# A change to a kernel

A Trainium2 kernel in raw Bass. Each change is traced through the code before it is run; then its result is given, and at the end why.

## The inputs

From the reference program:

~~~python
kernel_name = 'mk_prb_d1_jaxref_r8_00d929'
~~~

The reference program's inputs, by name, type and shape:

~~~text
L0_attn_x: float32 [32, 256, 128]
L0_attn_Wq: float32 [128, 128]
L0_attn_bq: float32 [128]
L0_attn_Wk: float32 [128, 128]
L0_attn_bk: float32 [128]
L0_attn_Wv: float32 [128, 128]
L0_attn_bv: float32 [128]
L0_attn_Wm: float32 [128, 128]
L0_attn_bm: float32 [128]
L0_ffn_w_ln1: float32 [128]
L0_ffn_Wq: float32 [128, 1024]
L0_ffn_Wkva: float32 [128, 48]
L0_ffn_Wkvb: float32 [16, 512]
L0_ffn_Wo: float32 [1024, 128]
L0_ffn_w_ln2: float32 [128]
L0_ffn_Wgate: float32 [128, 8]
L0_ffn_expert_bias: float32 [8]
L0_ffn_Wg: float32 [8, 128, 64]
L0_ffn_Wu: float32 [8, 128, 64]
L0_ffn_Wd: float32 [8, 64, 128]
L0_ffn_sWg: float32 [1, 128, 64]
L0_ffn_sWu: float32 [1, 128, 64]
L0_ffn_sWd: float32 [1, 64, 128]
~~~

## The kernel

This version passes the check below. Parts that the changes do not touch are left out, as marked.

~~~python
from contextlib import ExitStack
import numpy as np
import concourse.bass as bass
from concourse import mybir
F32 = mybir.dt.float32
F32R = mybir.dt.float32r
BF16 = mybir.dt.bfloat16
ALU = mybir.AluOpType
ACT = mybir.ActivationFunctionType
AX = mybir.AxisListType
H = 16
D = 128
S = 256
EPS = 1e-5
BIG = -1e30
WIDE = [(0, 0), (0, 2), (0, 4), (0, 6), (1, 4), (1, 6)]
UNITS = [(kt, qt, 8 * hh) for hh in range(2) for kt, qt in ((0, 0), (0, 1), (1, 1))]
class Seen:
    def __init__(self, e):
        self.e, self.had = e, {}
    def wait_ge(self, sem, value):
        if self.had.get(id(sem), 0) < value:
            self.had[id(sem)] = value
            self.e.wait_ge(sem, value)
def bc(ap, n):
    return ap.unsqueeze(1).broadcast_to([ap.shape[0], n, ap.shape[1]])
def bl(ap, n):
    return ap.unsqueeze(len(ap.shape)).broadcast_to([*ap.shape, n])
def build(nc, I, out, NB):
    with ExitStack() as ctx:
        def sb(name, shape, dt=F32):
            return ctx.enter_context(nc.sbuf_tensor(name, shape, dt))
        def sem(name):
            return ctx.enter_context(nc.semaphore(name))
        MX = ctx.enter_context(nc.psum_tensor("psm", [128, 2, 512], F32))
        EX = ctx.enter_context(nc.psum_tensor("pse", [128, 2, 512], F32))
        PV = ctx.enter_context(nc.psum_tensor("psv", [128, 512], F32))
        MISC = [ctx.enter_context(nc.psum_tensor(f"ps{i}", [128, 512], F32)) for i in range(3)]
        xs = sb("xs", [128, 12, 128])
        qsA = [sb(f"qsA{i}", [98, H, S], BF16) for i in range(2)]
        ksA = [sb(f"ksA{i}", [98, H, S], BF16) for i in range(2)]
        qsB = [sb(f"qsB{i}", [128, H, S], F32R) for i in range(2)]
        ks1 = [sb(f"ks1{i}", [98, S], F32R) for i in range(2)]
        ksm = sb("ksm", [128, 4, 128], F32R)
        same = sb("same", [32, S], F32R)
        ks2 = [sb(f"ks2{i}", [98, S], F32R) for i in range(2)]
        vA = [sb(f"vA{i}", [128, 2, H, 9]) for i in range(3)]
        vB = [sb(f"vB{i}", [128, 2, 17]) for i in range(3)]
        PTs = sb("PT", [128, 4, 2, 512])
        PT = [PTs[:, i] for i in range(4)]
        R0 = [sb(f"R0{i}", [128, H, 8]) for i in range(2)]
        R1 = [sb(f"R1{i}", [128, H, 4]) for i in range(2)]
        negm = [sb(f"negm{i}", [128, 32]) for i in range(2)]
        cA = sb("cA", [128, 2, 32], BF16)
        cB = sb("cB", [128, 2, 32], F32R)
        ident = sb("ident", [128, 128])
        identb = sb("identb", [128, 128], BF16)
        maskb = sb("maskb", [128, 128], BF16)
        cs4 = sb("cs4", [128, 3, S])
        kcs = sb("kcs", [96, 2, S])
        wqk = sb("wqk", [128, 2, 256], F32R)
        wvA = sb("wvA", [128, 2, 128], F32R)
        wmA = sb("wmA", [128, 128])
        cols = sb("cols", [128, 5])
        crow = sb("crow", [128, 128])
        wqx = sb("wqx", [128, 2, 768], F32R)
        wkk = sb("wkk", [128, 2, 192], F32R)
        wvo = sb("wvo", [128, 2, 128])
        gw = sb("gw", [128, 8])
        gb = sb("gb", [128, 8])
        pri = sb("pri", [128, 8])
        wgs = sb("wgs", [128, 2, 640], F32R)
        wus = sb("wus", [128, 2, 512], F32R)
        wds = sb("wds", [128, 5, 128])
        selr = sb("selr", [128, 4, 128], F32R)
        half = sb("half", [128, 16])
        xs2 = sb("xs2", [128, 2, 512], F32R)
        xn = [sb(f"xn{i}", [128, 2, 128]) for i in range(4)]
        h1 = sb("h1", [128, 2, 128])
        pA = sb("pA", [128, 3, 2, S], BF16)
        tc_ = sb("tc_", [128, 2, 2, S])
        ts_ = sb("ts_", [128, 2, 2, S])
        fA, rA = ts_[:, 0], ts_[:, 1]
        pB = sb("pB", [128, 2, 3, 2, S], F32R)
        kt_ = sb("kt_", [96, 2, S])
        OT = [sb(f"OT{i}", [128, 512]) for i in range(2)]
        rden = [sb(f"rden{i}", [128, 16]) for i in range(2)]
        AT = sb("AT", [128, 2, 128])
        BT = sb("BT", [128, 2, 256])
        aT = sb("aT", [128, 768])
        x2T = aT[:, 0:512]
        yy = sb("yy", [128, 4, 128])
        zz = [sb(f"zz{i}", [128, 4, 128]) for i in range(2)]
        x2 = sb("x2", [128, 512], F32R)
        x2lo = sb("x2lo", [128, 512], F32R)
        hT = sb("hT", [128, 5, 512])
        th = [sb(f"th{i}", [128, 512]) for i in range(2)]
        cbs = [sb(f"cbs{i}", [128, 512]) for i in range(2)]
        st = sb("st", [128, 8, 6])
        mv = sb("mv", [128, 8, 2])
        sm = sb("sm", [128, 8, 16])
        rt = sb("rt", [128, 12, 4, 8])
        rs = sb("rs", [128, 12, 4])
        ct2 = sb("ct2", [128, 512], F32R)
        chi = sb("chi", [128, 4, 8], F32R)
        sq, dT = th[0], th[1]
        scrA = [nc.dram_tensor(f"scrA{i}", (3, 2, 128, S), BF16).ap() for i in range(2)]
        scrB = [nc.dram_tensor(f"scrB{i}", (12, 128, S), F32).ap() for i in range(2)]
        d_x = [sem(f"d_x{i}") for i in range(3)]
        d_w = [sem(f"d_w{i}") for i in range(4)]
        d_aw, d_ar = ([sem(f"d_a{n}{i}") for i in range(2)] for n in "wr")
        d_a0 = sem("d_a0")
        d_bw = [sem(f"d_bw{i}") for i in range(2)]
        d_br = [[sem(f"d_br{i}{j}") for j in range(2)] for i in range(2)]
        d_mk = sem("d_mk")
        d_c = [sem(f"d_c{i}") for i in range(2)]
        d_o = [sem(f"d_o{i}") for i in range(2)]
        s_mx, s_mr, s_ex, s_pt, s_pv, s_ot = (sem(n) for n in ("s_mx", "s_mr", "s_ex", "s_pt", "s_pv", "s_ot"))
        s_sd = sem("s_sd")
        s_full, s_free = ([sem(f"s_{n}{i}") for i in range(3)] for n in ("full", "free"))
        s_rm, s_cc = sem("s_rm"), sem("s_cc")
        s_st1, s_pw1, s_st2, s_pw2, s_xn, s_xt = (sem(n) for n in ("s_st1", "s_pw1", "s_st2", "s_pw2", "s_xn", "s_xt"))
        s_pa0, s_ra, s_pa1, s_pa2 = (sem(n) for n in ("s_pa0", "s_ra", "s_pa1", "s_pa2"))
        s_pb0, s_tr, s_pb1, s_pb2, s_kt, s_ks, s_km, s_mk = (sem(n) for n in ("s_pb0", "s_tr", "s_pb1", "s_pb2", "s_kt", "s_ks", "s_km", "s_mk"))
        s_y, s_z, s_sq, s_ms, s_x2, s_xl = (sem(n) for n in ("s_y", "s_z", "s_sq", "s_ms", "s_x2", "s_xl"))
        s_dd, s_ee, s_cm, s_th, s_h = (sem(n) for n in ("s_dd", "s_ee", "s_cm", "s_th", "s_h"))
        s_half, s_zq, s_zk, s_k1, s_ksi, s_wa, s_wn, s_wb, s_sa, s_sb = (
            sem(n) for n in ("s_half", "s_zq", "s_zk", "s_k1", "s_ksi", "s_wa", "s_wn", "s_wb", "s_sa", "s_sb"))
        s_bv = sem("s_bv")
        s_v, s_g = sem("s_v"), sem("s_g")
        raw = hT[:, 0].rearrange("p (g c) -> p g c", g=4)
        raw2 = BT[:, 0].rearrange("p (g r) -> p g r", g=4)
        raw3 = PTs[:, 2, 0].rearrange("p (g c) -> p g c", g=4)
        selw = OT[1][0:16].rearrange("p (f m) -> p f m", f=4)
        stage = pB[:].rearrange("p u k a t -> p (u k a t)").bitcast(F32)
        sqk, sx, skk = stage[:, 0:256], stage[:, 256:768], stage[:, 768:960]
        w1, w2 = cols[:, 2:3], cols[:, 3:4]
        TH = (0, 1, 3, 4, 2)
        WQK, WIDB, WX, WKK, WN, WMASK, WV = range(1, 8)
        WGU, WSEL, WD, WGW = 3, 4, 5, 6
        use, turns, ends = {}, [0] * 3, [(-99, 0)] * 3
        def claim(w, now, hold, *task):
            i = ends.index(min(ends))
            assert ends[i][0] <= now, task
            ends[i] = now + hold, len(use)
            use[task] = i, turns[i]
            if turns[i]:
                w.wait_ge(s_free[i], turns[i])
            turns[i] += 1
            return MISC[i], s_full[i]
        def arrived(w, *task):
            i, n = use[task]
            w.wait_ge(s_full[i], n + 1)
            return MISC[i], s_free[i]
        def released(w, *task):
            i, n = use[task]
            w.wait_ge(s_free[i], n + 1)
        def unit(br, b, u):
            return 12 * b + 6 * br + u
        def seeds(g):
            return 2 * (g // 3) + g % 3 // 2
        block = ctx.enter_context(nc.Block())
        @block.tensor
        def _(e):
            w = Seen(e)
            now = 0
            def mm(o, l, r, start, stop):
                return e.matmul(o, l, r, start=start, stop=stop, skip_group_check=True)
            def mm3(o, l, r, start, stop):
                mm(o, l[0], r[0], start, False)
                mm(o, l[0], r[1], False, False)
                return mm(o, l[1], r[0], False, stop)
            def mask(bk, i, start):
                w.wait_ge(s_wa, WMASK)
                return mm(bk[:, i].rearrange("p (h q) -> p h q", h=4), identb[:], bc(maskb[:], 4), start, True)
            def scores(br, b, bk, u, i, K, start):
                s = b % 2
                kt, qt, h0 = UNITS[u]
                keys, queries = slice(128 * kt, 128 * kt + 128), slice(128 * qt, 128 * qt + 128)
                if br == 0:
                    for j in range(4):
                        h = h0 + 4 * i + j
                        t = mm(bk[:, i, 128 * j:128 * j + 128], ksA[s][0:K, h, keys], qsA[s][0:K, h, queries], start and j == 0, True)
                else:
                    o = bk[:, i].rearrange("p (h q) -> p h q", h=4)
                    r = qsB[s][0:K, h0 + 4 * i:h0 + 4 * i + 4, queries]
                    mm(o, ks1[s][0:K, keys], r, start, False)
                    t = mm(o, ks2[s][0:K, keys], r, False, True)
                return t
            def wide_scores(b, u, i):
                s, (kt, q0) = b % 2, WIDE[u]
                keys, queries = slice(128 * kt, 128 * kt + 128), slice(32 * (q0 + i), 32 * (q0 + i) + 32)
                o = MX[:, i].rearrange("p (h q) -> p h q", h=H)
                if kt == q0 // 4:
                    mm(o, ksm[:, (q0 + i) % 4], qsB[s][:, :, queries], True, False)
                else:
                    mm(o, ks1[s][0:96, keys], qsB[s][0:96, :, queries], True, False)
                return mm(o, ks2[s][0:96, keys], qsB[s][0:96, :, queries], False, True)
            def max_unit(br, b, u):
                g = unit(br, b, u)
                if g >= 1:
# ... lines 202 to 213 stand in the diff
                        w.wait_ge(s_km, 2 * b + 1 + u // 4)
                if br == 1:
                    for i in range(2):
                        t = wide_scores(b, u, i)
                else:
                    for i in range(2):
                        t = scores(br, b, MX, u, i, 96, True)
                    if UNITS[u][0] == UNITS[u][1]:
                        for i in range(2):
                            t = mask(MX, i, False)
                t.then_inc(s_mx, 1)
            def exp_unit(br, b, u):
                g = unit(br, b, u)
                if g == 0:
                    for i in range(2):
                        mask(EX, i, True)
                else:
                    w.wait_ge(s_pt, g)
                w.wait_ge(d_c[br], 32 * (b + 1))
                diagonal = UNITS[u][0] == UNITS[u][1]
                for i in range(2):
                    if diagonal and g:
                        w.wait_ge(s_sd, 2 * seeds(g) - 1 + i)
                    t = scores(br, b, EX, u, i, 98, not diagonal)
                t.then_inc(s_ex, 1)
            def pv_half(br, b, hh):
                n = 4 * b + 2 * br + hh
                w.wait_ge(s_pt, 3 * n + 3)
                released(w, ("v", "k2")[br], b)
                w.wait_ge(s_sa, 1)
                if n:
                    w.wait_ge(s_ot, n)
                for u in range(3 * hh, 3 * hh + 3):
                    kt, qt, h0 = UNITS[u]
                    for i in range(8):
                        a, j = divmod(i, 4)
                        v = vA[b % 3][:, kt, h0 + i, :] if br == 0 else vB[b % 3][:, kt, :]
                        c = 256 * a + 128 * qt
                        t = mm(PV[32 * j:32 * j + (9, 17)[br], c:c + 128], v,
                               PT[unit(br, b, u) % 4][:, a, 128 * j:128 * j + 128], u == 3 * hh and a == 0, True)
                t.then_inc(s_pv, 1)
            def join_max(br, b):
                bk, f = claim(w, now, 0, "join", br, b)
                w.wait_ge(s_rm, 2 * b + br + 1)
                e.transpose(bk[:, 0:128], R0[br][:].rearrange("p h q -> p (h q)"), ident[:]).then_inc(f, 1)
            def norm(br, b, hh):
                n = 4 * b + 2 * br + hh
                bk, f = claim(w, now, 0, "norm", br, b, hh)
                w.wait_ge(s_ot, n + 1)
                for qt in range(2):
                    for a in range(2):
                        c = 256 * qt + 128 * a
                        t = e.transpose(bk[:, c:c + 128], OT[n % 2][:, 256 * a + 128 * qt:256 * a + 128 * qt + 128], ident[:])
                t.then_inc(f, 1)
            def prep_x(b):
                bk, f = claim(w, now, 0, "x", b)
                w.wait_ge(s_xn, b + 1)
                w.wait_ge(d_w[0], 64)
                for i in range(2):
                    e.transpose(bk[:, 128 * i:128 * i + 128], xn[b % 4][:, i, :], ident[:])
                for i in range(2):
                    t = e.transpose(bk[:, 256 + 128 * i:384 + 128 * i], h1[:, i, :], ident[:])
                t.then_inc(f, 1)
# ... lines 277 to 423 left out
            for c in range(-1, NB + 3):
# ... lines 425 to 428 left out
                moe, done = 0 <= p < NB // 2, 1 <= p <= NB // 2
                for k in range(12):
# ... lines 431 to 482 left out
                    if k == 0:
                        if body:
                            join_max(1, c)
                        if even and done:
                            moe_d(p - 1, (1,))
                    if k == 1 and even and done:
                        moe_d(p - 1, (2, 3))
                    if k == 2:
                        if soon:
                            prep_qk(n2)
                        if even and done:
# ... lines 494 to 506 left out
                        if soon:
                            prep_rope(n2, 1)
                        if even and moe:
                            moe_x(p)
                        if odd and moe:
                            moe_sel(p, 1)
                        if body:
                            norm(0, c, 1)
                    if k == 8:
                        if even and moe:
                            moe_gate(p)
                        if odd and moe:
                            moe_u(p, 2)
                    if k == 10:
                        if moe:
                            moe_u(p, (0, 3)[odd])
                        if body:
                            norm(1, c, 0)
                    if k == 11:
                        if even and moe:
                            moe_u(p, 1)
                        if odd and moe:
                            moe_d(p, (4, 0))
        @block.vector
        def _(e):
            w = Seen(e)
            own = [0]
            def step(i):
                own[0] += 1
                i.then_inc(s_v, 1)
            def after():
                w.wait_ge(s_v, own[0])
            def stats(b):
                c, o = slice(2 * (b % 6), 2 * (b % 6) + 2), 2 * (b % 4)
                w.wait_ge(d_x[b // 2 % 3], 16 * (b // 6 + 1))
                for i in range(2):
                    step(e.bn_stats(st[:, o + i, :], xs[:, 2 * (b % 6) + i, :]))
                    after()
                    step(e.bn_aggr(mv[:, o + i, :], st[:, o + i, :]))
                after()
                step(e.tensor_copy(sm[:, 6, c], mv[:, o:o + 2, 0]))
                e.tensor_scalar(sm[:, 0, c], mv[:, o:o + 2, 1], EPS, None, ALU.add).then_inc(s_st1, 1)
            def stats2(b):
                c, o = slice(2 * (b % 6), 2 * (b % 6) + 2), 2 * (b % 4)
                w.wait_ge(s_pw1, b + 1)
                step(e.tensor_tensor(sm[:, 2, c], sm[:, 1, c], sm[:, 1, c], ALU.mult))
                after()
                step(e.tensor_tensor(sm[:, 3, c], sm[:, 2, c], mv[:, o:o + 2, 1], ALU.mult))
                after()
                e.tensor_scalar(sm[:, 7, c], sm[:, 3, c], EPS, None, ALU.add).then_inc(s_st2, 1)
            def prep_n(b):
                c = slice(2 * (b % 6), 2 * (b % 6) + 2)
                w.wait_ge(s_pw2, 1)
                step(e.tensor_tensor(sm[:, 5, c], sm[:, 1, c], sm[:, 4, c], ALU.mult))
                after()
                for i in range(2):
                    j = 2 * (b % 6) + i
                    e.tensor_scalar(xn[b % 4][:, i, :], xs[:, j, :], sm[:, 6, j:j + 1], sm[:, 1, j:j + 1], ALU.subtract, ALU.mult)
                    t = e.tensor_scalar(h1[:, i, :], xs[:, j, :], sm[:, 6, j:j + 1], sm[:, 5, j:j + 1], ALU.subtract, ALU.mult)
                t.then_inc(s_xn, 1)
            def prep_xlo(b):
                bk, f = arrived(w, "x", b)
                w.wait_ge(s_xt, b + 1)
                e.tensor_tensor(xs2[:, 1], bk[:], xs2[:, 0].bitcast(F32), ALU.subtract).then_inc(f, 1)
            def prep_a0(b):
                released(w, "qk", b)
                if b >= 1:
                    w.wait_ge(d_aw[(b - 1) % 2], 16 * ((b - 1) // 2 + 1))
                e.tensor_copy(pA[:, 0], fA[:]).then_inc(s_pa0, 1)
            def prep_a1(b):
                w.wait_ge(s_ra, b + 1)
                e.tensor_copy(pA[:, 1], rA[:]).then_inc(s_pa1, 1)
            def prep_blo(b):
                bk, f = arrived(w, "np", b)
                w.wait_ge(s_pb0, b + 1)
                e.tensor_tensor(pB[:, 1, 0], bk[:].rearrange("p (a t) -> p a t", a=2), pB[:, 0, 0].bitcast(F32), ALU.subtract).then_inc(f, 1)
            def prep_rope(b, a):
                bk, f = arrived(w, "rope", a, b)
                bk3 = bk[:].rearrange("p (a t) -> p a t", a=2)
                w.wait_ge(d_w[2], 48)
                w.wait_ge(s_pa2, b + 1)
                if b >= 1:
                    w.wait_ge(s_pb2, b)
                e.tensor_tensor(tc_[:, a], bk3, bc(cs4[:, 0], 2), ALU.mult)
                e.tensor_tensor(ts_[:, a, 1], bk3[:, 0, :], cs4[:, 1, :], ALU.mult)
                e.tensor_tensor(ts_[:, a, 0], bk3[:, 1, :], cs4[:, 2, :], ALU.mult).then_inc(f, 1)
            def prep_v(b):
                bk, f = arrived(w, "v", b)
                if b >= 3:
                    w.wait_ge(s_pv, 4 * (b - 2))
                v = bk[:].rearrange("p (i u h d) -> p i h d u", i=2, u=2, h=H)
                e.tensor_reduce(vA[b % 3][:, :, :, 0:8], v, AX.X, ALU.add).then_inc(f, 1)
            def prep_k2(b):
                bk, f = arrived(w, "k2", b)
                if b >= 3:
                    w.wait_ge(s_pv, 4 * (b - 2))
                e.tensor_copy(vB[b % 3][:, :, 0:16], bk[:, 0:32].rearrange("p (a r) -> p a r", a=2)).then_inc(f, 1)
            def prep_kk(b):
                bk, f = arrived(w, "kk", b)
                w.wait_ge(d_w[2], 48)
                if b >= 1:
                    arrived(w, "k2", b - 1)
                    w.wait_ge(s_ks, b)
                e.tensor_tensor(kt_[:, 0:2], bk[0:96, :].rearrange("p (a t) -> p a t", a=2), kcs[:], ALU.mult).then_inc(f, 1)
                released(w, "kk", b)
                e.tensor_tensor(kt_[:, 0], kt_[:, 0], kt_[:, 1], ALU.add).then_inc(s_kt, 1)
            def prep_ks(b):
                s = b % 2
                w.wait_ge(s_kt, b + 1)
                if b >= 2:
                    w.wait_ge(s_ex, unit(1, b - 2, 5) + 1)
                w.wait_ge(s_ksi, s + 1)
                step(e.tensor_copy(ks1[s][0:96, :], kt_[:, 0]))
                after()
                e.tensor_tensor(ks2[s][0:96, :], kt_[:, 0], ks1[s][0:96, :].bitcast(F32), ALU.subtract).then_inc(s_ks, 1)
            def max_unit(br, b, u):
                g = unit(br, b, u)
                if br == 0:
                    kt, qt, h0 = UNITS[u]
                    red = R0[0][:, h0:h0 + 8, 4 * qt:4 * qt + 4] if kt == 0 else R1[0][:, h0:h0 + 8, :]
                else:
                    kt, q0 = WIDE[u]
                    red = (R1 if kt else R0)[1][:, :, q0 - 4 * kt:q0 - 4 * kt + 2].rearrange("p h q -> p q h")
                w.wait_ge(s_mx, g + 1)
                if b >= 1:
                    arrived(w, "join", br, b - 1)
                e.tensor_reduce(red, MX[:].rearrange("p i (c q) -> p (i c) q", q=32), AX.X, ALU.max, apply_transpose=True).then_inc(s_mr, 1)
            def join_max(br, b):
                w.wait_ge(s_mr, unit(br, b, 5) + 1)
                e.tensor_tensor(R0[br][:, :, 4:8], R0[br][:, :, 4:8], R1[br][:], ALU.max).then_inc(s_rm, 1)
            def max_row(br, b):
                bk, f = arrived(w, "join", br, b)
                cc = (cA, cB)[br]
                if b >= 1:
                    w.wait_ge(d_c[br], 32 * b)
# ... lines 642 to 647 left out
            def norm(br, b, hh):
                o = (4 * b + 2 * br + hh) % 2
                d = (8, 16)[br]
                bk, f = arrived(w, "norm", br, b, hh)
# ... lines 652 to 658 left out
                dst = (AT, BT)[br][:].rearrange("p q (h r) -> p q h r", r=d)[:, :, 8 * hh:8 * hh + 8, :]
                e.tensor_tensor(dst, v[:, :, :, 0:d], bl(rd, d), ALU.mult).then_inc(f, 1)
# ... lines 661 to 679 left out
            def moe_route1(p):
                bk, f = arrived(w, "gate", p)
                w.wait_ge(d_w[3], 192)
                e.tensor_tensor(L, bk[:, 0:32].rearrange("p (i x) -> p i x", i=4), bc(gb[:], 4), ALU.add).then_inc(f, 1)
# ... lines 684 to 688 left out
                step(e.scalar_tensor_tensor(Q1, DD, 0.0, bc(pri[:], 4), ALU.is_ge, ALU.mult))
# ... lines 690 to 696 left out
            def moe_route3(p):
# ... lines 698 to 702 left out
                step(e.tensor_tensor(Q2, Q2, bc(pri[:], 4), ALU.mult))
# ... lines 704 to 747 left out
            def split(hi, lo, src):
                step(e.tensor_copy(hi, src))
                after()
                return e.tensor_tensor(lo, src, hi.bitcast(F32), ALU.subtract)
# ... lines 752 to 755 left out
            def setup_stack(i):
                e.memset(ksA[i][:], 0.0).then_inc(s_zk, 1)
# ... lines 758 to 827 left out
            for c in range(-1, NB + 3):
# ... lines 829 to 831 left out
                moe, done = 0 <= p < NB // 2, 1 <= p <= NB // 2
                for k in range(12):
# ... lines 834 to 838 left out
                    if k == 3 and even and done:
# ... lines 840 to 886 left out
                        if before:
                            norm(1, c - 1, 1)
                        if soon:
                            prep_xlo(n2)
                    if k == 2:
                        if n1 < NB:
                            prep_ks(n1)
                        if odd and moe:
                            moe_hg(p, 4)
                    if k == 3:
                        if soon:
                            prep_a0(n2)
                        if soon3:
                            stats(n2 + 1)
                    if k == 4:
                        if soon:
                            prep_blo(n2)
                    if k == 5:
                        if n1 < NB:
                            join_max(0, n1)
                        if soon:
                            prep_rope(n2, 0)
                    if k == 6:
                        if even and moe:
                            moe_ms(p)
                        if n1 < NB:
                            max_row(0, n1)
                        if soon3:
                            stats2(n2 + 1)
                    if k == 8:
                        if even and moe:
                            moe_split(p)
                        if odd and moe:
                            moe_hg(p, 2)
                    if k == 9 and even and moe:
                        moe_hg(p, 0)
                        moe_route1(p)
                    if k == 10:
                        if odd and moe:
                            moe_hg(p, 3)
                        if even and moe:
                            moe_route2(p)
                    if k == 11:
                        if n1 < NB:
                            join_max(1, n1)
                        if even and moe:
                            moe_hg(p, 1)
                            moe_route3(p)
        @block.scalar
        def _(e):
            w = Seen(e)
            def prep_x(b):
                bk, f = arrived(w, "x", b)
                if b >= 1:
                    arrived(w, "rope", 1, b - 1)
                    arrived(w, "v", b - 1)
                e.activation(xs2[:, 0], bk[:], ACT.Copy).then_inc(s_xt, 1)
            def prep_qk(b):
                bk, f = arrived(w, "qk", b)
                if b >= 1:
                    w.wait_ge(s_tr, 2 * b)
                e.activation(fA[:, 0, :], bk[:, 0:256], ACT.Identity, bias=cols[:, 0:1])
                e.activation(fA[:, 1, :], bk[:, 256:512], ACT.Identity, bias=cols[:, 1:2]).then_inc(f, 1)
            def prep_nope(b):
                bk, f = arrived(w, "np", b)
                if b >= 1:
                    w.wait_ge(d_bw[(b - 1) % 2], 16 * ((b - 1) // 2 + 1))
                e.activation(pB[:, 0, 0], bk[:].rearrange("p (a t) -> p a t", a=2), ACT.Copy).then_inc(s_pb0, 1)
            def prep_rot(b):
                w.wait_ge(s_tr, 2 * b + 2)
                e.activation(pB[:, 0, 1:3], tc_[:].rearrange("p a x t -> p x a t"), ACT.Copy).then_inc(s_pb1, 1)
            def exp_unit(br, b, u, row):
                g = unit(br, b, u)
                w.wait_ge(s_ex, g + 1)
                if g >= 4:
                    w.wait_ge(s_pv, (g - 4) // 3 + 1)
                else:
                    w.wait_ge(s_wb, WGU)
                    arrived(w, "wv")
                e.activation(PT[g % 4], EX[:], ACT.Exp, scale=(8.0 ** -0.5, 0.125)[br]).then_inc(s_pt, 1)
                if row:
                    max_row(*row)
                if g % 3 and g + 1 < 12 * NB:
                    w.wait_ge(s_pt, g + 1)
                    for i in range(2):
                        e.activation(EX[:, i].rearrange("p (h q) -> p h q", h=4), bc(maskb[:], 4), ACT.Copy).then_inc(s_sd, 1)
            def evict(br, b, hh):
                n = 4 * b + 2 * br + hh
                w.wait_ge(s_pv, n + 1)
                if n >= 2:
                    m = n - 2
                    arrived(w, "norm", m // 2 % 2, m // 4, m % 2)
                else:
                    w.wait_ge(s_wb, WSEL)
                e.activation(OT[n % 2][:], PV[:], ACT.Copy).then_inc(s_ot, 1)
            def tail(b):
                bk, f = arrived(w, "ta", b)
                released(w, "wvt")
                if b >= 1:
                    arrived(w, "to", b - 1)
                if b >= 2:
                    arrived(w, "gate", (b - 2) // 2)
                    w.wait_ge(s_xl, (b - 2) // 2 + 1)
                e.activation(aT[:, 0:256], bk[:, 0:256], ACT.Copy).then_inc(f, 1)
                bk, f = arrived(w, "tb", b)
                e.activation(aT[:, 256:768], bk[:], ACT.Copy).then_inc(f, 1)
            def max_row(br, b):
                s = b % 2
                w.wait_ge(s_cc, 2 * b + br + 1)
                if b >= 2:
                    w.wait_ge(s_ex, unit(br, b - 2, 5) + 1)
                w.wait_ge(s_zq, s + 1)
                for r in range(2):
                    dst, src = (qsA, qsB)[br][s][96 + r:97 + r, :, :], (cA, cB)[br][:, r]
                    if br:
                        dst, src = dst.bitcast(F32), src.bitcast(F32)
                    e.dma_start(dst.rearrange("o h (b c) -> o (h b) c", c=32), src).then_inc(d_c[br], 16)
            def moe_sq(p, a):
                w.wait_ge(s_y, 2 * p + 2)
                if p >= 1:
                    released(w, "mt", p - 1)
                released(w, "row")
                for i in range(2 * a, 2 * a + 2):
                    t = e.activation(sq[:, 128 * i:128 * i + 128], yy[:, i, :], ACT.Square, accum_out=rs[:, 0, i:i + 1])
                t.then_inc(s_sq, 1)
            def moe_x(p):
                bk, f = arrived(w, "mx", p)
                e.activation(x2T, bk[:], ACT.Copy).then_inc(f, 1)
            def moe_exp(p):
                w.wait_ge(s_dd, p + 1)
                e.activation(rt[:, 2], rt[:, 1], ACT.Exp).then_inc(s_ee, 1)
            def moe_c(p):
                bk, f = arrived(w, "ct", p)
# ... lines 1020 to 1039 left out
            def setup_stack(i):
                w.wait_ge(s_zk, i + 1)
                e.activation(ksA[i][96:98, :, :], ksA[i][96:98, :, :], ACT.Copy, bias=1.0).then_inc(s_k1, 1)
# ... lines 1043 to 1047 left out
            for c in range(-1, NB + 3):
# ... lines 1049 to 1051 left out
                moe, done = 0 <= p < NB // 2, 1 <= p <= NB // 2
                for k in range(12):
# ... lines 1054 to 1059 left out
                    if k == 2:
                        if even and done:
# ... lines 1062 to 1107 left out
        def _(e):
# ... lines 1109 to 1139 left out
            def prep_r0(b):
# ... lines 1141 to 1143 left out
                e.tensor_tensor(rA[:], fA[:], pA[:, 0], ALU.subtract).then_inc(s_ra, 1)
            def prep_r1(b):
                w.wait_ge(s_pa1, b + 1)
                e.tensor_tensor(pA[:, 2], rA[:], pA[:, 1], ALU.subtract).then_inc(s_pa2, 1)
# ... lines 1148 to 1150 left out
            def prep_rlo(b):
                rot = tc_[:].rearrange("p a x t -> p x a t")
                w.wait_ge(s_pb1, b + 1)
                e.tensor_tensor(pB[:, 1, 1:3], rot, pB[:, 0, 1:3].bitcast(F32), ALU.subtract).then_inc(s_pb2, 1)
            def prep_km(b, kt):
# ... lines 1156 to 1158 left out
                e.tensor_copy(ksm[0:96], bc(ks1[b % 2][0:96, 128 * kt:128 * kt + 128], 4)).then_inc(s_km, 1)
            def tail(b):
# ... lines 1161 to 1166 left out
                e.tensor_tensor(z, z, bc(crow[:], 2), ALU.add).then_inc(s_z, 1)
# ... lines 1168 to 1173 left out
                released(w, "sel", f, p)
                e.tensor_tensor(hT[:, f, :], th[f % 2][:], cbs[f % 2][:], ALU.mult).then_inc(s_h, 1)
            e.memset(half[:], -0.5).then_inc(s_half, 1)
            stats(0)
            stats2(0)
            stats(1)
            stats2(1)
            e.memset(qsA[0][:], 0.0).then_inc(s_zq, 1)
            prep_r0(0)
            prep_r1(0)
            prep_n(1)
            prep_rope(0, 0)
            prep_rope(0, 1)
            prep_rlo(0)
            e.memset(qsA[1][:], 0.0).then_inc(s_zq, 1)
            for c in range(-1, NB + 3):
                n1, n2, p = c + 1, c + 2, c // 2 - 1
                even, odd = c % 2 == 0, c % 2 == 1
                before, soon, soon3 = 1 <= c <= NB, c + 2 < NB, c + 3 < NB
                moe, done = 0 <= p < NB // 2, 1 <= p <= NB // 2
                for k in range(12):
                    if k == 3 and soon:
                        prep_r0(n2)
                    if k in (4, 8) and n1 < NB:
                        prep_km(n1, k // 8)
                    if k == 4:
                        if before:
                            tail(c - 1)
                        if soon:
                            prep_r1(n2)
                        if soon3:
                            stats(n2 + 1)
                    if k == 5 and soon:
                        prep_rope(n2, 0)
                    if k == 6 and odd and moe:
                        moe_h(p, 0)
                    if k == 7:
                        if even and moe:
                            moe_x(p)
                        if soon3:
                            stats2(n2 + 1)
                        if soon:
                            prep_rope(n2, 1)
                    if k == 8 and odd and moe:
                        moe_h(p, 1)
                    if k == 9:
                        if odd and moe:
                            moe_h(p, 2)
                        if soon:
                            prep_rlo(n2)
                    if k == 10 and soon3:
                        prep_n(n2 + 1)
                    if k == 11 and odd and moe:
                        moe_h(p, 3)
        @block.sync
        def _(e):
            w = Seen(e)
            def load_x(c):
                j = c % 3
                if c >= 3:
                    w.wait_ge(s_z, 2 * c - 4)
                e.dma_start(xs[:, 4 * j:4 * j + 4, :], I["x"][512 * c:512 * c + 512, :].rearrange("(n p) c -> p n c", p=128)).then_inc(d_x[j], 16)
            def stack_a(b):
# ... lines 1237 to 1243 stand in the diff
                    w.wait_ge(s_ex, unit(0, b - 2, 5) + 1)
# ... lines 1245 to 1260 stand in the diff
                w.wait_ge(d_bw[s], 16 * (b // 2 + 1))
# ... lines 1262 to 1272 stand in the diff
            load_x(0)
            for i, pairs in enumerate((
                    ((ident[:], I["ident"]), (cols[:], I["cols"]), (sqk[:, 0:128], I["Wq"]), (sqk[:, 128:256], I["Wk"])),
                    ((raw2, I["WkvbT"]), (raw, I["WnT"]), (sx, I["Wx"]), (skk, I["Wkk"]), (th[0][:, 0:128], I["mask"]),
                     (th[1][:, 0:128], I["Wv"])),
                    ((cs4[:], I["cs"]), (kcs[:], I["kcs"]), (selw, I["sel"])),
                    ((raw3, I["WoN"]), (wmA[:], I["Wm"]), (crow[:], I["bm"].broadcast_to([128, 128])), (gw[:], I["Wgate"]),
                     (gb[:], I["eb"].broadcast_to([128, 8])), (pri[:], I["pri"].broadcast_to([128, 8])),
                     (PT[0][:, 0].rearrange("p (e i) -> p e i", e=8), I["Wg"].rearrange("e c i -> c e i")), (PT[0][:, 1, 0:64], I["sWg"][0]),
                     (PT[1][:, 0].rearrange("p (e i) -> p e i", e=8), I["Wu"].rearrange("e c i -> c e i")), (PT[0][:, 1, 64:128], I["sWu"][0]),
                     (wds[:, 0:4, :], I["Wd"].rearrange("(t e) i c -> (e i) t c", e=2)), (wds[0:64, 4, :], I["sWd"][0])))):
                if i == 3:
                    load_x(1)
                if i == 3:
                    e.dma_start(zz[0][96:128], I["above"]).then_inc(d_mk, 16)
                    e.dma_start(zz[1][0:32, 0:2, :].rearrange("p i c -> p (i c)"), I["same"]).then_inc(d_mk, 16)
                for dst, src in pairs:
                    e.dma_start(dst, src).then_inc(d_w[i], 16)
            stack_a(0)
            w.wait_ge(s_mk, 1)
            for s in range(2):
                e.dma_start(qsB[s][98:128].bitcast(F32), bc(same[2:32].bitcast(F32), H)).then_inc(d_mk, 16)
            stack_b(0)
            read_b(0, 0)
            read_b(0, 1)
            for c in range(-1, NB + 3):
                n2, p = c + 2, c // 2 - 1
                even, soon, done = c % 2 == 0, c + 2 < NB, 1 <= p <= NB // 2
                for k in range(12):
                    if k == 3 and even and done:
                        store(p - 1)
                    if k == 5 and soon:
                        stack_a(n2)
                    if k == 6 and even and c // 2 + 2 < NB // 2:
                        load_x(c // 2 + 2)
                    if k == 11 and soon:
                        stack_b(n2)
                        read_b(n2, 0)
                        read_b(n2, 1)
            w.wait_ge(d_o[0], 16 * (NB // 4))
            w.wait_ge(d_o[1], 16 * (NB // 4))
def layout(inputs):
    f = {k: np.asarray(v) for k, v in inputs.items()}
    A, B = "L0_attn_", "L0_ffn_"
    a = {"x": f[A + "x"].reshape(-1, 128)}
    heads_last = np.arange(128).reshape(16, 8).T.reshape(-1)
    a["Wq"], a["Wk"] = f[A + "Wq"][:, heads_last], f[A + "Wk"][:, heads_last]
    for n in ("Wv", "Wm"):
        a[n] = f[A + n]
    a["cols"] = np.stack([f[A + "bq"][heads_last], f[A + "bk"][heads_last], f[B + "w_ln1"], f[B + "w_ln2"], f[A + "bv"]], axis=1)
    a["bm"] = f[A + "bm"].reshape(1, 128)
    wq = f[B + "Wq"].reshape(128, 16, 64)
    a["WnT"] = wq[:, :, 0:32].reshape(128, 4, 4, 32).transpose(2, 3, 1, 0).reshape(128, 4, 128)
    pairs = wq[:, :, 32:].reshape(128, 2, 8, 16, 2)
    a["Wx"] = pairs.transpose(0, 4, 1, 3, 2).reshape(128, 512)
    blocks = np.zeros((4, 32, 4, 4, 16), np.float32)
    for j in range(4):
        blocks[j, :, :, j, :] = f[B + "Wkvb"].reshape(16, 4, 4, 32)[:, :, j, :].transpose(2, 1, 0)
    a["WkvbT"] = blocks.reshape(128, 4, 64)
    a["WoN"] = f[B + "Wo"].reshape(4, 4, 64, 128)[:, :, 0:32, :].transpose(1, 2, 0, 3).reshape(128, 4, 128)
    kv = f[B + "Wkva"]
    lat, k0, k1 = kv[:, 0:16], kv[:, 16::2], kv[:, 17::2]
    a["Wkk"] = np.concatenate([lat, k0, k1] * 2 + [lat, k1, k0] * 2, axis=1)
# ... lines 1336 to 1355 left out
def kernel(**inputs):
# ... lines 1357 to 1360 left out
    for name, v in layout(inputs).items():
        arrays[f"in_{name}"] = v
        aps[name] = nc.dram_tensor(f"in_{name}", v.shape, mybir.dt.from_np(v.dtype), kind="ExternalInput").ap()
    n = arrays["in_x"].shape[0]
    o = nc.dram_tensor("out_0", (n, 128), F32, kind="ExternalOutput").ap()
# ... lines 1366 to 1368 left out
~~~

## The check

Each version is built for the chip and then run in the instruction-level simulator with its race detector on. The run must end, and the outputs must be finite and agree with the reference within bounds. A version can fail by a data race, a semaphore race, a deadlock, NaN or inf, wrong values, a read of memory that it has not written, or a refusal by the build. The simulator fills memory that was never written with NaN and refuses most reads of bytes that still belong to an earlier tile.

## Change 1, to the kernel above

~~~diff
--- before.py
+++ after.py
@@ -202,12 +202,12 @@
                     w.wait_ge(s_mr, g)
                 if br == 0:
                     if b or u >= 3:
-                        w.wait_ge(d_ar[b % 2], 192 * (b // 2 + 1))
+                        w.wait_ge(d_ar[b % 2], 96 * (b // 2 + 1))
                     else:
-                        w.wait_ge(d_a0, 192)
+                        w.wait_ge(d_a0, 96)
                 else:
                     for hh in range(2):
-                        w.wait_ge(d_br[b % 2][hh], 112 * (b // 2 + 1))
+                        w.wait_ge(d_br[b % 2][hh], 32 * (b // 2 + 1))
                     w.wait_ge(d_mk, 64)
                     w.wait_ge(s_ks, b + 1)
                     if u not in (2, 3):
@@ -1237,7 +1237,7 @@
                 s = b % 2
                 w.wait_ge(s_pa2, b + 1)
                 if b >= 2:
-                    w.wait_ge(d_ar[s], 192 * (b // 2))
+                    w.wait_ge(d_ar[s], 96 * (b // 2))
                 e.dma_start(scrA[s].rearrange("x q p t -> p (x q) t"), pA[:].rearrange("p x q t -> p (x q) t")).then_inc(d_aw[s], 16)
                 w.wait_ge(d_aw[s], 16 * (b // 2 + 1))
                 if b >= 2:
@@ -1245,16 +1245,18 @@
                 w.wait_ge(s_zq, s + 1)
                 w.wait_ge(s_k1, s + 1)
                 for h, n, done in ((0, 16, d_ar[s]),) if b else ((0, 8, d_a0), (8, 8, d_ar[0])):
-                    for q, dst, order in ((0, qsA[s], (0, 0, 0, 1, 1, 2)), (1, ksA[s], (0, 1, 2, 0, 1, 0))):
-                        for r, part in enumerate(order):
-                            e.dma_start(dst[8 * r:8 * r + 8, h:h + n, :],
-                                        scrA[s][part, q].rearrange("(d h) t -> d h t", d=8)[:, h:h + n, :]).then_inc(done, 16)
+                    for q, dst in ((0, qsA[s]), (1, ksA[s])):
+                        for r, m in ((0, 3), (3, 2), (5, 1)):
+                            src = scrA[s][0:m, 1].rearrange("x (d h) t -> x d h t", d=8) if q else \
+                                bc(scrA[s][(0, 0, 0, 1, 1, 2)[r], 0], m).rearrange("(d h) x t -> x d h t", d=8)
+                            src = src[:, :, h:h + n, :].rearrange("x d h t -> x d (h t)")
+                            e.dma_start(dst[8 * r:8 * (r + m), h:h + n, :].rearrange("(x d) h t -> x d (h t)", d=8), src).then_inc(done, 16)
             def stack_b(b):
                 s = b % 2
                 w.wait_ge(s_pb2, b + 1)
                 if b >= 2:
                     for hh in range(2):
-                        w.wait_ge(d_br[s][hh], 112 * (b // 2))
+                        w.wait_ge(d_br[s][hh], 32 * (b // 2))
                 e.dma_start(scrB[s].rearrange("x p t -> p x t"), pB[:].bitcast(F32).rearrange("p u k a t -> p (u k a) t")).then_inc(d_bw[s], 16)
             def read_b(b, hh):
                 s = b % 2
@@ -1262,11 +1264,8 @@
                 if b >= 2:
                     w.wait_ge(s_ex, unit(1, b - 2, 3 * hh + 2) + 1)
                 e.dma_start(qsB[s][96:98, 8 * hh:8 * hh + 8, :].bitcast(F32), bc(same[0:2].bitcast(F32), 8)).then_inc(d_br[s][hh], 16)
-                for x in range(2):
-                    for kd in range(3):
-                        r0 = 48 * x + 16 * kd
-                        src = scrB[s][6 * x + 2 * kd + hh].rearrange("(r h) t -> r h t", r=16)
-                        e.dma_start(qsB[s][r0:r0 + 16, 8 * hh:8 * hh + 8, :].bitcast(F32), src).then_inc(d_br[s][hh], 16)
+                src = scrB[s].rearrange("(x a) (r h) t -> a x r (h t)", a=2, r=16)[hh]
+                e.dma_start(qsB[s][0:96, 8 * hh:8 * hh + 8, :].bitcast(F32).rearrange("(x r) h t -> x r (h t)", r=16), src).then_inc(d_br[s][hh], 16)
             def store(p):
                 released(w, "mt", p)
                 e.dma_start(out[512 * p:512 * p + 512, :].rearrange("(n p) c -> p n c", p=128), zz[p % 2][:]).then_inc(d_o[p % 2], 16)
~~~

### Trace

1. Diff, hunk by hunk.
 - PE `max_unit`: waits on `d_ar` go from 192 to 96 per use, `d_a0` from 192 to 96, `d_br[..][hh]` from 112 to 32 per use.
 - Sync `stack_a`: the guard before the `scrA[s]` rewrite goes from 192 to 96. Six 8-partition reads per tensor become three reads of 24, 16 and 8 partitions, with a broadcast DRAM source for `qsA` and a strided one for `ksA`.
 - Sync `stack_b`: the guard on `d_br[s][hh]` goes from 112 to 32.
 - Sync `read_b`: six 16-partition reads become one 96-partition read. The `same` copy into rows 96:98 stays.

2. `stack_a` counts. The inner loops are two tensors times three groups, so six DMAs of +16 per `(h, n, done)` entry, which is 96. For b=0 the entries are `(0, 8, d_a0)` and `(8, 8, d_ar[0])`: `d_a0`=96 and `d_ar[0]`=96. For b=1, `d_ar[1]`=96. For b=2, `d_ar[0]`=192, and PE waits `96 * (2 // 2 + 1)` = 192. For b=3, `d_ar[1]`=192 against 96*2. For the last b = NB-1, the total is 96*(b//2+1). Every wait asks for the full total.

3. Can a wait be met by a mixture of two rounds? For b=2 the sync queue first waits `d_ar[0] >= 96`, the entire first round, before it issues the `scrA[0]` write and then the next reads. The rounds are therefore separated, and an early per-engine increment of round two cannot stand in for round one. `d_a0` is used in one round only.

4. `read_b` counts. One `same` copy and one block read give 32 per half. For b=0 and b=1 each of four semaphores reaches 32; b=2 takes `d_br[0][hh]` to 64, and PE waits 32*2 = 64. The guard in `stack_b(2)` is `32 * (2 // 2)` = 32, taken for both halves before round two is issued. These totals match as well.

5. Row mapping for `ksA`. The old order was (0,1,2,0,1,0) for r=0..5. New: r=0, m=3 reads `scrA[s][0:3, 1]`, parts 0,1,2 to rows 0:24; r=3, m=2 reads parts 0,1 to rows 24:40; r=5, m=1 reads part 0 to rows 40:48. This is the same order.

6. Row mapping for `qsA`. The old order was (0,0,0,1,1,2). `(0, 0, 0, 1, 1, 2)[r]` at r=0,3,5 gives 0,1,2, repeated 3, 2 and 1 times by `bc(..., m)`. `bc` inserts the count at dim 1: [128, m, 256]; `"(d h) x t -> x d h t"` with d=8 gives [m, 8, 16, 256] with a zero step on x. Only the source repeats, which the Trainium skill's DMA page permits; each destination element is named once.

7. Can `(h t)` be merged? In DRAM, h steps 256 and t steps 1 over 256, also after slicing `h:h+n`, since h has a uniform step. The run is n*256 elements. In SBUF, `qsA` has h step 256, so the same run exists. Shapes are [m, 8, 2048] for n=8 and [m, 8, 4096] for n=16 on both sides.

8. `read_b` source. Old index: `6 * x + 2 * kd + hh`, with destination row 48x+16kd. New: `(x a)` with a=2 has index 2X+a; with a=hh and X=3x+kd this is 6x+2kd+hh. Destination row 16X equals 48x+16kd. First: X=0, hh=0 reads slot 0 to rows 0:16. Middle: X=3 reads slot 6 to rows 48:64. Last: X=5, hh=1 reads slot 11 to rows 80:96. With r=16, h=8 and (h t)=2048, both sides are [6, 16, 2048].

9. SBUF-side form. Is the destination one that mis-addresses? The Trainium skill's DMA page warns about an SBUF pattern whose non-leading dim steps whole partitions, with `(k p) f -> p k f` as its example. The new destination `"(x r) h t -> x r (h t)"` as written has x stepping 16 rows and r stepping one row (4096 elements). Taken literally on the chip, r=15 would reach 15*16 KiB = 240 KiB further in one partition, outside 224 KiB. So as written the form falls under the warning.

10. Refinement of step 9. Unlike the cited example, x and r are in natural order: step 16*row count 6 and step row count 16 are exactly one dim, step row count 96. The same holds for `(x d)` in `qsA` and `ksA`: 8*row by m and row by 8 equal row by 8m. The traversal is plain ascending partitions. The two sides of a DMA here need not keep equal dim lists, since `max_row` already pairs a [1, 128, 32] destination with a [128, 32] source. Whether these dims are joined when lowered is not shown. Under flat indexing the values are right either way; under unjoined literal lowering they are wrong. This remains the open risk.

11. DRAM ordering. The `scrA` reads follow `w.wait_ge(d_aw[s], 16 * (b // 2 + 1))`, and the `scrB` read follows `w.wait_ge(d_bw[s], 16 * (b // 2 + 1))`. The whole write has landed in each case.

12. SBUF reuse. `qsA` and `ksA` writes keep `w.wait_ge(s_ex, unit(0, b - 2, 5) + 1)`, `s_zq` and `s_k1`. Rows 0:48 stay apart from rows 96:98, which `max_row` and `setup_stack` write. The `read_b` write covers heads 8hh:8hh+8 of rows 0:96 and keeps its wait on `s_ex` for unit 3hh+2. The neighbouring `same` DMA writes rows 96:98, so the two unordered DMAs are disjoint. No guard went with the removed loops.

13. First half of b=0. `d_a0` reads of `scrA[0]` are not in the `d_ar[0]` total awaited before the b=2 rewrite. The b=2 write also waits for `s_pa2` at 3, but the main closure is PE's `d_a0 >= 96` before `max_unit(0, 0, 0)`. `w.wait_ge(s_mr, g)`, the later units and exp work follow from it, and no order there was removed. The count is still the full one.

14. Limits. Descriptor counts are small: 96 long runs, far below 65,535. No space changes. Source dtypes match: BF16 to BF16, and F32 to bitcast F32, so no cast is asked of the sync queue.

15. Weighing. Counts, index maps and hazards all close. The riskiest access is the 96-row `qsB` write split as x and r; it is closed only as far as `"(x r) h t -> x r (h t)"` is a uniform ascending walk of rows 0:96. If that form is taken literally, wrong bytes or a refusal would come first. The forecast is a pass, with that doubt kept.

Verdict before the run: it passes the check (chance of passing: 64 in 100).

### Result

The version was refused by the build.

~~~text
AssertionError: Cannot rearrange SBTensorHandle or PSumTensorHandle across different partitions
  line 1365, in kernel: build(nc, aps, o, n // 256)
  line 1228, in build: @block.sync
  line 1290, in _: stack_a(0)
  line 1253, in stack_a: e.dma_start(dst[8 * r:8 * (r + m), h:h + n, :].rearrange("(x d) h t -> x d (h t)", d=8), src).then_inc(done, 16)
~~~

## Trying a fix

Step 9 found this form. The message's line 1253 is the `(x d)` destination in `stack_a`, splitting `ksA`/`qsA` partitions; `read_b` repeats it with `(x r)` on `qsB`. The patch pairs whole-row destinations with scratch layouts whose sources merge, and with unbroadcast `qsA` rows in a matching pair order.

~~~diff
--- before.py
+++ after.py
@@ -105,6 +105,6 @@
         chi = sb("chi", [128, 4, 8], F32R)
         sq, dT = th[0], th[1]
-        scrA = [nc.dram_tensor(f"scrA{i}", (3, 2, 128, S), BF16).ap() for i in range(2)]
-        scrB = [nc.dram_tensor(f"scrB{i}", (12, 128, S), F32).ap() for i in range(2)]
+        scrA = [nc.dram_tensor(f"scrA{i}", (3, 128, 2 * S), BF16).ap() for i in range(2)]
+        scrB = [nc.dram_tensor(f"scrB{i}", (6, 128, 2 * S), F32).ap() for i in range(2)]
         d_x = [sem(f"d_x{i}") for i in range(3)]
         d_w = [sem(f"d_w{i}") for i in range(4)]
@@ -203,7 +203,7 @@
                 if br == 0:
                     if b or u >= 3:
-                        w.wait_ge(d_ar[b % 2], 96 * (b // 2 + 1))
+                        w.wait_ge(d_ar[b % 2], 112 * (b // 2 + 1))
                     else:
-                        w.wait_ge(d_a0, 96)
+                        w.wait_ge(d_a0, 112)
                 else:
                     for hh in range(2):
@@ -1238,6 +1238,6 @@
                 w.wait_ge(s_pa2, b + 1)
                 if b >= 2:
-                    w.wait_ge(d_ar[s], 96 * (b // 2))
-                e.dma_start(scrA[s].rearrange("x q p t -> p (x q) t"), pA[:].rearrange("p x q t -> p (x q) t")).then_inc(d_aw[s], 16)
+                    w.wait_ge(d_ar[s], 112 * (b // 2))
+                e.dma_start(scrA[s].rearrange("x p t -> p x t"), pA[:].rearrange("p x q t -> p x (q t)")).then_inc(d_aw[s], 16)
                 w.wait_ge(d_aw[s], 16 * (b // 2 + 1))
                 if b >= 2:
@@ -1246,10 +1246,10 @@
                 w.wait_ge(s_k1, s + 1)
                 for h, n, done in ((0, 16, d_ar[s]),) if b else ((0, 8, d_a0), (8, 8, d_ar[0])):
-                    for q, dst in ((0, qsA[s]), (1, ksA[s])):
-                        for r, m in ((0, 3), (3, 2), (5, 1)):
-                            src = scrA[s][0:m, 1].rearrange("x (d h) t -> x d h t", d=8) if q else \
-                                bc(scrA[s][(0, 0, 0, 1, 1, 2)[r], 0], m).rearrange("(d h) x t -> x d h t", d=8)
-                            src = src[:, :, h:h + n, :].rearrange("x d h t -> x d (h t)")
-                            e.dma_start(dst[8 * r:8 * (r + m), h:h + n, :].rearrange("(x d) h t -> x d (h t)", d=8), src).then_inc(done, 16)
+                    parts = scrA[s].rearrange("x (d h) (q t) -> q (x d) h t", d=8, q=2)
+                    for q, dst, runs in ((0, qsA[s], ((0, 0, 3), (3, 0, 2), (5, 0, 1))),
+                                         (1, ksA[s], ((0, 0, 2), (2, 0, 2), (4, 0, 1), (5, 2, 1)))):
+                        for r, x, m in runs:
+                            e.dma_start(dst[8 * r:8 * (r + m), h:h + n, :],
+                                        parts[q, 8 * x:8 * (x + m), h:h + n, :]).then_inc(done, 16)
             def stack_b(b):
                 s = b % 2
@@ -1258,5 +1258,5 @@
                     for hh in range(2):
                         w.wait_ge(d_br[s][hh], 32 * (b // 2))
-                e.dma_start(scrB[s].rearrange("x p t -> p x t"), pB[:].bitcast(F32).rearrange("p u k a t -> p (u k a) t")).then_inc(d_bw[s], 16)
+                e.dma_start(scrB[s].rearrange("x p t -> p x t"), pB[:].bitcast(F32).rearrange("p u k a t -> p (u k) (a t)")).then_inc(d_bw[s], 16)
             def read_b(b, hh):
                 s = b % 2
@@ -1265,6 +1265,6 @@
                     w.wait_ge(s_ex, unit(1, b - 2, 3 * hh + 2) + 1)
                 e.dma_start(qsB[s][96:98, 8 * hh:8 * hh + 8, :].bitcast(F32), bc(same[0:2].bitcast(F32), 8)).then_inc(d_br[s][hh], 16)
-                src = scrB[s].rearrange("(x a) (r h) t -> a x r (h t)", a=2, r=16)[hh]
-                e.dma_start(qsB[s][0:96, 8 * hh:8 * hh + 8, :].bitcast(F32).rearrange("(x r) h t -> x r (h t)", r=16), src).then_inc(d_br[s][hh], 16)
+                src = scrB[s].rearrange("x (r h) (a t) -> a (x r) h t", a=2, r=16)[hh]
+                e.dma_start(qsB[s][0:96, 8 * hh:8 * hh + 8, :].bitcast(F32), src).then_inc(d_br[s][hh], 16)
             def store(p):
                 released(w, "mt", p)
~~~

Destinations now slice whole partitions. In DRAM, x steps 65536 elements, equal to 8 times 8192 for `scrA` and 16 times 4096 for `scrB`, so the groups merge. Query parts 0,1,2,0,1,0 against key parts 0,1,0,1,0,2 keep all six products. Seven reads give 112 at every wait. The remaining risk is a refused DRAM rearrangement or an unseen scratch user; both seem unlikely. Chance of passing: 87 in 100.

The patched version passed the check.

The run confirms that whole-row destinations build and that the new scratch layouts and pair order give values within bounds; no chip ran it. The patch cures the fault. It gives up part of the merging: `ksA` takes four reads per entry instead of three, so the count is 112, and `qsA` loses its broadcast source. The `read_b` hunk was not tested apart from the `stack_a` hunk. Nor does the run show that whole-row destinations need the new scratch layouts, as the text before the patch has it: such destinations with the old layouts and the merged sources were not tried.

## Why change 1 failed

The deciding rule is the builder's own: a `rearrange` of an `SBTensorHandle` or `PSumTensorHandle` may not regroup its partitions, in whatever order they are walked. The Trainium skill's DMA page gives the related rule that partitions come from dim 0 alone. Before the change each destination was a plain slice such as `dst[8 * r:8 * r + 8, h:h + n, :]`, and only DRAM was split.

On a chip. The build refuses this version, so no program exists and nothing reaches a chip.

The trace in hindsight. The forecast was wrong at step 10. Step 9 had quoted the right warning for `"(x r) h t -> x r (h t)"`. Step 10 then set it aside because x and r are "in natural order", and took an even walk of partitions to make the split acceptable. Its precedent from `max_row`, `"o h (b c) -> o (h b) c"`, leaves the partition dim `o` whole, so it shows only that the two sides may differ in shape. The SBUF rearranges printed in the patched version keep their partition dim whole, while splits such as `(d h)` and `(r h)` stand on DRAM. Step 15 named the refusal as a possibility but ranked it below a pass.

Step 13 closes the `d_a0` reads without a full chain. A better line is the vector queue's `join_max(0, n1)` at c=-1. It waits for `s_mr` at 6, which needs the tensor queue past `d_a0`, before `prep_a0(2)`. The counts of steps 2 and 4 and the row maps of steps 5, 6 and 8 recount correctly.

To carry over. When a change merges several DMAs by reshaping, check each SBUF-side `rearrange` for a split of the partition dim, even one in ascending order. Put such regrouping on the DRAM side, or keep separate DMAs with plain partition slices.
